# A change to a kernel

A Trainium2 kernel in raw Bass. Each change is traced through the code before it is run; then its result is given, and at the end why.

## The inputs

The reference program's inputs, by name, type and shape:

~~~text
x: float32 [4, 512, 512]
ctx_2048: float32 [4, 512, 512]
L0_ffn_attn_norm_w: float32 [512]
L0_ffn_q_w: float32 [2048, 512]
L0_ffn_k_w: float32 [512, 512]
L0_ffn_v_w: float32 [512, 512]
L0_ffn_o_w: float32 [512, 2048]
L0_ffn_q_norm_w: float32 [128]
L0_ffn_k_norm_w: float32 [128]
L0_ffn_ffn_norm_w: float32 [512]
L0_ffn_gate_w: float32 [8, 512]
L0_ffn_wg: float32 [8, 352, 512]
L0_ffn_wu: float32 [8, 352, 512]
L0_ffn_wd: float32 [8, 512, 352]
~~~

## The kernel

This version passes the check below. Parts that the changes do not touch are left out, as marked.

~~~python
import concourse.bass as bass
from concourse import mybir
from contextlib import ExitStack
F32 = mybir.dt.float32
F32R = mybir.dt.float32r
BF16 = mybir.dt.bfloat16
U32 = mybir.dt.uint32
I32 = mybir.dt.int32
ALU = mybir.AluOpType
ACT = mybir.ActivationFunctionType
AX = mybir.AxisListType
B, S, D = 4, 512, 512
P = 128
NT = B * S // P
TT = S // P
KC = D // P
HD = 128
HQ, HKV = 16, 4
G = HQ // HKV
E, I = 8, 352
# ... lines 21 to 28 left out
class Steps:
    def __init__(self, engine, sem, base=0):
        self.engine, self.sem, self.base, self.n = engine, sem, base, 0
    def done(self, ins):
        self.n += 1
        ins.then_inc(self.sem, 1)
    def wait(self):
        self.engine.wait_ge(self.sem, self.base + self.n)
    def chain(self, ins):
        self.done(ins)
        self.wait()
def wait_apart(engine, passed, sem, value):
    engine.wait_ge(sem, value)
    engine.sem_inc(passed, 1)
# ... lines 43 to 45 left out
    for _ in range(3):
# ... lines 47 to 56 left out
        hT_dram = nc.dram_tensor("hT_scratch", (B, P, 2 * KC * S), F32, kind="Internal").ap()
# ... lines 58 to 60 left out
            tokT = [moe.enter_context(nc.sbuf_tensor(f"tokT_{n}", [P, KC, B * S], F32R)) for n in ("hi", "lo")]
# ... lines 62 to 64 left out
def quant_projection(nc, x, ctxT, w_attn, ident_d, acc, ident, identb, x1_dram, hT_dram):
    with ExitStack() as ctx:
        def sb(name, shape, dt=F32):
            return ctx.enter_context(nc.sbuf_tensor(name, shape, dt))
        def sem(name):
            return ctx.enter_context(nc.semaphore(name))
# ... lines 71 to 96 left out
        hT = [sb(f"hT_{n}", [P, KC, S], F32R) for n in ("hi", "lo")]
# ... lines 98 to 100 left out
        const_in, ctx_in, x_in = sem("const_in"), [sem(f"ctx_in{i}") for i in range(B)], [sem(f"x_in{i}") for i in range(B)]
        identb_ready, ctx_colmax, ctx_max = sem("identb_ready"), sem("ctx_colmax"), sem("ctx_max")
        passed = sem("passed1")
# ... lines 104 to 164 left out
        def _(pe):
# ... lines 166 to 189 left out
        def _(dve):
            pre = Steps(dve, dve_step)
# ... lines 192 to 206 left out
            with dve.Fori(0, B) as b:
# ... lines 208 to 249 left out
                wait_apart(dve, passed, part_used, TT * KC * (b + 1))
# ... lines 251 to 259 left out
                nc.vector.tensor_scalar(var[:, :], var[:, :], 1e-6, None, ALU.add).then_inc(x1_ready, 1)
                dve.wait_ge(x1_ready, b + 1)
                rsqrt(nc, own.chain, rstd[:, :], var[:, :], t1[:, :], t2[:, :])
                for t in range(TT):
                    nc.vector.tensor_scalar(hn[:, t, :], acc[:, bass.ds(b * TT + t, 1), :].rearrange("p a d -> p (a d)"),
                                            rstd[:, t:t + 1], None, ALU.mult).then_inc(hn_ready, 1)
                for t in range(TT):
                    dve.wait_ge(hi_ready, TT * b + t + 1)
                    for k in range(KC):
                        last = nc.vector.scalar_tensor_tensor(hT[1][:, k, t * P:(t + 1) * P], trh[t % 2][:, k * P:(k + 1) * P],
                                                              wcol[:, k:k + 1], hT[0][:, k, t * P:(t + 1) * P].bitcast(F32),
                                                              ALU.mult, ALU.subtract)
# ... lines 272 to 278 stand in the diff
            return ctx.enter_context(nc.sbuf_tensor(name, shape, dt))
        def sem(name):
            return ctx.enter_context(nc.semaphore(name))
        CH = 512
        NCH, RING, QKV = 10, 5, 6
        R = G * HD + HD
        KEYS = [(q + 1) * P for q in range(TT)]
# ... lines 286 to 304 stand in the diff
        n1, n2 = sb("n1", [P, TT * (G + 1)]), sb("n2", [P, TT * (G + 1)])
        scale = [sb(f"scale{i}", [P, TT, G]) for i in range(2)]
        nscale = [sb(f"nscale{i}", [P, TT, G]) for i in range(2)]
        top, bias = sb("top", [P, G * TT]), sb("bias", [P, G * TT])
# ... lines 309 to 328 stand in the diff
        def wkv(i, k):
# ... lines 330 to 339 stand in the diff
            sp.dma_start(prob[0][:, 1024:1024 + P], mask_d).then_inc(const_in, 16)
            for s in range(QKV):
# ... lines 342 to 399 stand in the diff
                    pe.wait_ge(kv_rotated, FREE[kv_rotated] + TT * j + t)
# ... lines 401 to 411 stand in the diff
                if i == 0:
                    pe.wait_ge(k_ready, j + 1)
                pe.wait_ge(qk_lo, FREE[qk_lo] + (G + 1) * j + i)
                at = G * HD if i == 0 else (i - 1) * HD
# ... lines 416 to 588 stand in the diff
                n, at, heads, name = (bank[1][:, 0:HD], G * HD, 1, "k") if kv else (bank[0][:, :], 0, G, "q")
                src = n.rearrange("p (h d) -> p h d", h=heads)
                if kv:
                    dve.wait_ge(kv_squared, FREE[kv_squared] + TT * j + t + 1)
                else:
                    dve.wait_ge(q_squared, FREE[q_squared] + TT * j + t + 1)
                    dve.wait_ge(rope_added, FREE[rope_added] + TT * j + t - 1)
                o = r[:, t, at:at + heads * HD].rearrange("p (h d) -> p h d", h=heads)
                o2 = rot[t % 2][:, at:at + heads * HD].rearrange("p (h d) -> p h d", h=heads)
                H = HD // 2
                c, s = tab[name, "c"][:, t, :], tab[name, "s"][:, t, :]
                nc.vector.tensor_tensor(o, src, c.unsqueeze(1).broadcast_to([P, heads, HD]), ALU.mult)
                nc.vector.tensor_tensor(o2[:, :, 0:H], src[:, :, H:HD], s[:, 0:H].unsqueeze(1).broadcast_to([P, heads, H]), ALU.mult)
                last = nc.vector.tensor_tensor(o2[:, :, H:HD], src[:, :, 0:H], s[:, H:HD].unsqueeze(1).broadcast_to([P, heads, H]), ALU.mult)
                if not kv:
                    last.then_inc(q_rotated, 1)
            def rest_kv(j, b, t):
# ... lines 606 to 715 stand in the diff
            return ctx.enter_context(nc.sbuf_tensor(name, shape, dt))
        def sem(name):
            return ctx.enter_context(nc.semaphore(name))
        x1 = sb("x1", [P, NT, D])
        wcol = sb("wcol2", [P, KC])
        gate = sb("gate", [P, KC, P])
        gs = [sb(f"gate_{n}", [P, KC, P], F32R) for n in ("hi", "lo")]
# ... lines 723 to 730 left out
        prob, chosen, rank = sb("rprob", [P, NT, E]), sb("chosen", [P, NT, E]), sb("rank", [P, NT, E])
# ... lines 732 to 735 left out
        const_in, x1_in = sem("rconst_in"), sem("x1_in")
        squares, hn_ready, tr_done, tok_hi, tok_lo = sem("squares"), sem("rhn_ready"), sem("rtr_done"), sem("tok_hi"), sem("tok_lo")
        gate_split, logit_done, lt_ready, lt_tr, logit_ready = (sem(n) for n in ("gate_split", "logit_done", "lt_ready", "lt_tr", "logit_ready"))
        shifted, exped, x1_added, own_sem = sem("shifted"), sem("exped"), sem("x1_added"), sem("rown")
        block = ctx.enter_context(nc.Block())
        @block.sync
        def _(sp):
# ... lines 743 to 747 left out
        def _(pool):
# ... lines 749 to 755 left out
        def _(act):
            act.wait_ge(const_in, 48)
            with act.Fori(0, B) as b:
                for t in range(TT):
                    last = nc.scalar.activation(junk[:, :], acc[:, bass.ds(b * TT + t, 1), :].rearrange("p a d -> p (a d)"), ACT.Square,
                                                accum_out=ms[:, t:t + 1])
                    last.then_inc(squares, 1)
                    act.wait_ge(squares, TT * b + t + 1)
                for t in range(TT):
                    act.wait_ge(tr_done, TT * b + t + 1)
                    for k in range(KC):
                        last = nc.scalar.activation(tokT[0][:, k, bass.ds(b * S + t * P, P)], tr[t % 2][:, k * P:(k + 1) * P], ACT.Copy,
                                                    scale=wcol[:, k:k + 1])
# ... lines 769 to 774 left out
        def _(pe):
# ... lines 776 to 795 left out
        def _(dve):
            pre = Steps(dve, own_sem)
# ... lines 798 to 842 left out
CW = 768
NCW = 6
def experts(nc, wexp, acc, tokT, combine, out):
    with ExitStack() as ctx:
        def sb(name, shape, dt=F32):
            return ctx.enter_context(nc.sbuf_tensor(name, shape, dt))
        def sem(name):
            return ctx.enter_context(nc.semaphore(name))
        stage = [sb(f"wstage{i}", [P, CW]) for i in range(2)]
        w = [[sb(f"we{i}_{n}", [P, NCW * CW], F32R) for n in ("hi", "lo")] for i in range(2)]
        gated = [sb(f"gated{i}", [P, S]) for i in range(2)]
        h = [[sb(f"h{i}_{n}", [P, IC, S], F32R) for n in ("hi", "lo")] for i in range(2)]
        bank = [ctx.enter_context(nc.psum_tensor(f"ebank{i}", [P, S], F32)) for i in range(8)]
        DOWN = 4
        stage_in = [sem(f"wstage_in{i}") for i in range(2)]
        passed = sem("passed3")
        w_hi, w_split, up_done, silu_done, gate_done = sem("we_hi"), sem("we_split"), sem("up_done"), sem("silu_done"), sem("gate_done")
        h_hi, h_lo, down_done, added, stored = sem("h_hi"), sem("h_lo"), sem("down_done"), sem("added"), sem("stored")
        FREE = {w_split: 2, gate_done: 2, h_lo: 2, down_done: 17, added: 4}
# ... lines 862 to 870 left out
        def _(sp):
# ... lines 872 to 881 left out
        def _(pool):
            with pool.Fori(0, E // 2) as g:
                for i in range(2 * NCW):
# ... lines 885 to 888 left out
                    sl = slice(c * CW, (c + 1) * CW)
# ... lines 890 to 893 left out
        def _(pe):
# ... lines 895 to 927 left out
        def _(act):
# ... lines 929 to 940 left out
        def _(dve):
            def add(g, n, t):
# ... lines 943 to 947 left out
            for s in (w_split, gate_done, h_lo, added):
                dve.sem_inc(s, FREE[s])
            with dve.Fori(0, E // 2) as g:
                for n in range(STEPS):
                    for c, downs in enumerate(((0,), (1, 2), (3,))):
# ... lines 953 to 955 left out
                        nc.vector.tensor_tensor(o[:, :], bank[2 * (k0 % 2) + 1][:, :], o[:, :], ALU.mult).then_inc(gate_done, 1)
                        dve.wait_ge(h_hi, IC * STEPS * g + k0 + 1)
                        nc.vector.tensor_tensor(h[n % 2][1][:, c, :], o[:, :], h[n % 2][0][:, c, :].bitcast(F32), ALU.subtract).then_inc(h_lo, 1)
# ... lines 959 to 963 left out
def kernel(x, ctx_2048, L0_ffn_attn_norm_w, L0_ffn_q_w, L0_ffn_k_w, L0_ffn_v_w, L0_ffn_o_w, L0_ffn_q_norm_w, L0_ffn_k_norm_w,
           L0_ffn_ffn_norm_w, L0_ffn_gate_w, L0_ffn_wg, L0_ffn_wu, L0_ffn_wd):
    import numpy as np
    import concourse.bacc as bacc
    from concourse.bass_utils import run_bass_kernel_spmd
    f = np.float32
    qT = np.asarray(L0_ffn_q_w).reshape(HKV, G * HD, D).transpose(0, 2, 1)
# ... lines 971 to 981 stand in the diff
        padded[:, :, :I] = np.asarray(a).transpose(0, 2, 1)
        padded = padded.reshape(E, KC, P, IP).transpose(0, 2, 1, 3).reshape(E, P, 2, CW)
        wexp[:, 2 * n:2 * n + 2] = padded.transpose(0, 2, 1, 3)
    padded = np.zeros((E, IP, D), f)
    padded[:, :I] = np.asarray(L0_ffn_wd).transpose(0, 2, 1)
    padded = padded.reshape(E, IC, P, D).transpose(0, 2, 1, 3).reshape(E, P, 2, CW)
    wexp[:, 4:6] = padded.transpose(0, 2, 1, 3)
# ... lines 989 to 993 left out
    mask = np.where(np.arange(P)[None, :] > np.arange(P)[:, None], f(-1e30), f(0.0)).astype(f)
# ... lines 995 to 1007 left out
~~~

## The check

Each version is built for the chip and then run in the instruction-level simulator with its race detector on. The run must end, and the outputs must be finite and agree with the reference within bounds. A version can fail by a data race, a semaphore race, a deadlock, NaN or inf, wrong values, a read of memory that it has not written, or a refusal by the build. The simulator fills memory that was never written with NaN and refuses most reads of bytes that still belong to an earlier tile. The race detector takes semaphore waits and drains, with what follows from them, as order. Queue order serves between TensorE's matmuls and transposes, except in the row-tile case below; on another engine it does not order a compute instruction's write after an earlier compute instruction's read, whatever the distance. It also counts as data races, when nothing orders them, two engines on one PSUM bank and 32-partition quadrant, reads included; two matmuls from different row tiles of one tiling mode into one bank and quadrant; and two Pool instructions in which different Q7 cores both read or both write the same 16 partitions, the cores being counted from each operand's start partition. A wait on an engine's compute instruction covers its earlier compute instructions. Most reads of SBUF or PSUM bytes last written under another tensor's name are refused, padding included.

## Change 1, to the kernel above

~~~diff
--- before.py
+++ after.py
@@ -272,7 +272,10 @@
                     last.then_inc(lo_ready, 1)
                 assert own.n == per_batch, own.n
 LOOP1_STEPS = 75
-ATTN_STEPS = 120
+FILL = {(0, 1): [("q", 0)], (0, 3): [("q", 1)], (0, 4): [("kv", 0)],
+        (1, 1): [("kv", 1)], (1, 2): [("q", 2)], (1, 3): [("kv", 2), ("o", 0)],
+        (2, 1): [("q", 3)], (2, 2): [("kv", 3)], (2, 3): [("o", 1)], (2, 4): [("n", 0)],
+        (3, 1): [("o", 2)], (3, 2): [("t", 0)], (3, 3): [("o", 3), ("t", 1), ("t", 2), ("t", 3)], (3, 4): [("t", 4)]}
 def attention(nc, wqkvo, qn, kn, cos, sin, mask_d, acc, ident, identb, hT_dram):
     with ExitStack() as ctx:
         def sb(name, shape, dt=F32):
@@ -286,19 +289,18 @@
         P_AT = [sum(KEYS[:q]) for q in range(TT)]
         QS = [S - j * P for j in range(TT)]
         PT_AT = [sum(QS[:j]) for j in range(TT)]
-        hT = [sb(f"hTb{i}", [P, 2, KC, S], F32R) for i in range(2)]
+        hT = sb("hTb", [P, 2, KC, S], F32R)
         stage = [sb(f"stage{i}", [P, CH]) for i in range(RING)]
         w = [sb(f"w_{n}", [P, NCH * CH], F32R) for n in ("hi", "lo")]
         tab = {(n, f): sb(f"tab_{n}_{f}", [P, TT, HD]) for n in "qk" for f in "cs"}
-        sq = sb("sq", [P, R])
         rot = [sb(f"rot{i}", [P, R]) for i in range(2)]
         r = sb("r", [P, TT, R])
         qT = [sb(f"qT_{n}", [P, G, S], F32R) for n in ("hi", "lo")]
-        kT = [sb(f"kT_{n}", [P, S], F32R) for n in ("hi", "lo")]
+        kT = [[sb(f"kT{i}_{n}", [P, S], F32R) for n in ("hi", "lo")] for i in range(2)]
         v = [[sb(f"v{i}_{n}", [P, TT, HD], F32R) for n in ("hi", "lo")] for i in range(2)]
         prob = [sb(f"prob{i}", [P, sum(KEYS)]) for i in range(2)]
         pT = [sb(f"pT_{n}", [P, sum(QS)], F32R) for n in ("hi", "lo")]
-        aT = [sb(f"aT_{n}", [P, G, S], F32R) for n in ("hi", "lo")]
+        aT = [[sb(f"aT{i}_{n}", [P, G, S], F32R) for n in ("hi", "lo")] for i in range(2)]
         mask = sb("mask", [P, P], BF16)
         ssum = sb("ssum", [P, TT, G + 1])
         rn = sb("rn", [P, TT, G + 1])
@@ -309,20 +311,19 @@
         total, rtotal = sb("total", [P, G * TT]), sb("rtotal", [P, G * TT])
         bank = [ctx.enter_context(nc.psum_tensor(f"bank{i}", [P, S], F32)) for i in range(8)]
         TR, SC, PT, PV = 2, 3, 5, 7
-        const_in, passed, maskf_ready = sem("const_in2"), sem("passed2"), sem("maskf_ready")
-        ht_in = [sem(f"ht_in{i}") for i in range(2)]
+        const_in, ht_in, mask_ready = sem("const_in2"), sem("ht_in"), sem("mask_ready")
         stage_in = [sem(f"stage_in{i}") for i in range(RING)]
         w_hi, w_split = sem("w_hi"), sem("w_split")
         projq, projkv = sem("projq"), sem("projkv")
-        q_squared, kv_squared, ssum_ready = sem("q_squared"), sem("kv_squared"), sem("ssum_ready")
+        q_squared, kv_squared = sem("q_squared"), sem("kv_squared")
         q_rotated, kv_rotated, rope_added, k_ready = sem("q_rotated"), sem("kv_rotated"), sem("rope_added"), sem("k_ready")
         qk_tr, qk_hi, qk_lo = sem("qk_tr"), sem("qk_hi"), sem("qk_lo")
         scored, biased, exp_done, inverted, prob_ready = sem("scored"), sem("biased"), sem("exp_done"), sem("inverted"), sem("prob_ready")
         pt_tr, pt_hi, pt_lo, pv_step = sem("pt_tr"), sem("pt_hi"), sem("pt_lo"), sem("pv_step")
         at_hi, at_lo, o_done, o_added = sem("at_hi"), sem("at_lo"), sem("o_done"), sem("o_added")
         dve_own = sem("dve_own")
-        FREE = {exp_done: 2, pt_lo: 2, pv_step: 4, at_lo: 1, o_added: 1, o_done: 1, projkv: 1, q_rotated: 1, q_squared: 1,
-                kv_rotated: 1, kv_squared: 1, ssum_ready: 1, rope_added: 2, qk_lo: 1}
+        FREE = {exp_done: 2, pt_lo: 2, pv_step: 4, at_lo: 1, o_added: 8, o_done: 5, projkv: 1, projq: 1, q_rotated: 1,
+                q_squared: 1, kv_rotated: 1, kv_squared: 1, rope_added: 2, qk_lo: 1}
         block = ctx.enter_context(nc.Block())
         def wq(i, k):
             return w[i][:, k * CH:(k + 1) * CH]
@@ -330,10 +331,27 @@
             return w[i][:, G * CH + k * 2 * HD:G * CH + (k + 1) * 2 * HD]
         def wo(i, h):
             return w[i][:, (QKV + h) * CH:(QKV + h + 1) * CH]
+        def batches(engine, attend):
+            attend(0, 0, True, False)
+            with engine.Fori(0, HKV - 1) as g:
+                for b in range(1, B):
+                    attend(g, b, False, False)
+                attend(g + 1, 0, False, False)
+            for b in range(1, B):
+                attend(HKV - 1, b, False, b == B - 1)
+        def fill(h, place, handlers, first, last):
+            for kind, i in FILL.get((h, place), ()):
+                if kind in handlers and not (first and kind == "o") and not (last and kind != "o"):
+                    handlers[kind](i)
         @block.sync
         def _(sp):
             def load(g, c, slot):
-                sp.dma_start(stage[slot][:, :], wqkvo[bass.ds(g, 1), c, :, :].rearrange("g p n -> (g p) n")).then_inc(stage_in[slot], 16)
+                src = wqkvo[g, c, :, :] if isinstance(g, int) else wqkvo[bass.ds(g, 1), c, :, :].rearrange("g p n -> (g p) n")
+                sp.dma_start(stage[slot][:, :], src).then_inc(stage_in[slot], 16)
+            def load_group(g, chunks):
+                for i in chunks:
+                    sp.wait_ge(w_split, NCH * g + QKV + i - RING + 1)
+                    load(g if i < NCH - QKV else g + 1, (QKV + i) % NCH, (QKV + i) % RING)
             for i, (norm, table) in enumerate(((qn, cos), (kn, sin))):
                 sp.dma_start(prob[i][:, 0:HD], norm.rearrange("(a d) -> a d", a=1).broadcast_to([P, HD])).then_inc(const_in, 16)
                 sp.dma_start(prob[i][:, 256:256 + TT * HD // 2], table).then_inc(const_in, 16)
@@ -342,58 +360,43 @@
                 if s >= RING:
                     sp.wait_ge(w_split, s - RING + 1)
                 load(0, s, s % RING)
-            with sp.Fori(0, HKV) as g:
-                for i in range(NCH):
-                    c = (QKV + i) % NCH
-                    sp.wait_ge(w_split, NCH * g + QKV + i - RING + 1)
-                    load(g if i < NCH - QKV else g + 1, c, (QKV + i) % RING)
-            sp.wait_ge(w_split, NCH * HKV + QKV)
+            with sp.Fori(0, HKV - 1) as g:
+                load_group(g, range(NCH))
+            load_group(HKV - 1, range(NCH - QKV))
+            sp.wait_ge(w_split, NCH * HKV)
         @block.gpsimd
         def _(pool):
-            def split(seq, c, slot, nth):
-                wait_apart(pool, passed, stage_in[slot], 16 * nth)
-                nc.gpsimd.tensor_copy(w[0][:, c * CH:(c + 1) * CH], stage[slot][:, :]).then_inc(w_hi, 1)
-                pool.wait_ge(w_hi, seq + 1)
-                nc.gpsimd.tensor_tensor(w[1][:, c * CH:(c + 1) * CH], stage[slot][:, :], w[0][:, c * CH:(c + 1) * CH].bitcast(F32),
-                                        ALU.subtract).then_inc(w_split, 1)
             def add_rope(j, t):
                 pool.wait_ge(kv_rotated, FREE[kv_rotated] + TT * j + t + 1)
                 nc.gpsimd.tensor_tensor(r[:, t, :], r[:, t, :], rot[t % 2][:, :], ALU.add).then_inc(rope_added, 1)
-            def normalise(it, h, q):
-                wait_apart(pool, passed, inverted, 16 * it + 4 * h + q + 1)
-                p = prob[h % 2][:, P_AT[q]:P_AT[q] + KEYS[q]]
-                nc.gpsimd.tensor_scalar(p, p, rtotal[:, 4 * h + q:4 * h + q + 1], None, ALU.mult).then_inc(prob_ready, 1)
+            def split_lo(s, c):
+                pool.wait_ge(w_hi, s + 1)
+                sl = slice(c * CH, (c + 1) * CH)
+                nc.gpsimd.tensor_tensor(w[1][:, sl], stage[c % RING][:, :], w[0][:, sl].bitcast(F32),
+                                        ALU.subtract).then_inc(w_split, 1)
+            def attend(g, b, first, last):
+                it = 4 * g + b
+                for h in range(G):
+                    for place in (1, 2, 3, 4):
+                        fill(h, place, {"kv": lambda t: add_rope(it + 1, t)}, first, last)
+                if b == 0:
+                    for c in range(QKV, NCH):
+                        split_lo(NCH * g + c, c)
+                if b == 2 and not (isinstance(g, int) and g == HKV - 1):
+                    for c in range(QKV):
+                        split_lo(NCH * (g + 1) + c, c)
             pool.sem_inc(rope_added, FREE[rope_added])
-            for s in range(QKV):
-                split(s, s, s % RING, s // RING + 1)
-            with pool.Fori(0, HKV) as g:
-                for t in range(TT):
-                    add_rope(4 * g, t)
-                pool.wait_ge(o_done, FREE[o_done] + 4 * TT * g)
-                for i in range(NCH - QKV):
-                    s = QKV + i
-                    split(NCH * g + s, s, s % RING, 2 * g + s // RING + 1)
-                for b in range(B):
-                    it = 4 * g + b
-                    if b == B - 1:
-                        pool.wait_ge(projkv, FREE[projkv] + 4 * TT * (g + 1))
-                    for h in range(G):
-                        for q in range(3):
-                            normalise(it, h, q)
-                        if b < B - 1:
-                            add_rope(it + 1, h)
-                        normalise(it, h, 3)
-                        if b == B - 1:
-                            for c in (2 * h, 2 * h + 1):
-                                if c < QKV:
-                                    s = NCH + c
-                                    split(NCH * g + s, c, s % RING, 2 * g + s // RING + 1)
+            for c in range(QKV):
+                split_lo(c, c)
+            for t in range(TT):
+                add_rope(0, t)
+            batches(pool, attend)
         @block.tensor
         def _(pe):
             def project(g, b, t, kv):
                 j = 4 * g + b
                 if t == 0 and not kv:
-                    pe.wait_ge(ht_in[b % 2], 16 * (2 * g + b // 2 + 1))
+                    pe.wait_ge(ht_in, 16 * (j + 1))
                 if b == 0 and t == 0:
                     pe.wait_ge(w_split, NCH * g + (QKV if kv else G))
                 if kv:
@@ -401,11 +404,13 @@
                 else:
                     pe.wait_ge(q_rotated, FREE[q_rotated] + TT * j + t)
                 if t == 0:
-                    pe.wait_ge(o_added, FREE[o_added] + (TT * j if b == 0 else TT * (j - 1)))
+                    pe.wait_ge(o_added, TT * j)
+                if t == 3 and not kv:
+                    pe.wait_ge(o_added, (TT * j + 1))
                 o = bank[1][:, 0:2 * HD] if kv else bank[0][:, :]
                 for k in range(KC):
                     for n, (a, c) in enumerate(SPLITS):
-                        last = nc.tensor.matmul(o, hT[b % 2][:, a, k, t * P:(t + 1) * P], wkv(c, k) if kv else wq(c, k),
+                        last = nc.tensor.matmul(o, hT[:, a, k, t * P:(t + 1) * P], wkv(c, k) if kv else wq(c, k),
                                                 start=(k == 0 and n == 0), stop=(k == KC - 1 and n == 2))
                 last.then_inc(projkv if kv else projq, 1)
             def transpose_qk(j, i):
@@ -416,173 +421,181 @@
                 for t in range(TT):
                     last = nc.tensor.transpose(bank[TR][:, t * P:(t + 1) * P], r[:, t, at:at + HD], ident[:, :])
                 last.then_inc(qk_tr, 1)
-            def score(it, h, q):
+            def score(it, b, h, q):
                 if q == 0:
                     pe.wait_ge(qk_lo, FREE[qk_lo] + (G + 1) * it + h + 2)
                 pe.wait_ge(exp_done, FREE[exp_done] + 16 * it + 4 * h + q - 1)
                 o = bank[SC + q % 2]
                 for n, (a, c) in enumerate(SPLITS):
-                    nc.tensor.matmul(o[:, 0:KEYS[q]], qT[a][:, h, q * P:(q + 1) * P], kT[c][:, 0:KEYS[q]], start=(n == 0), stop=False)
+                    nc.tensor.matmul(o[:, 0:KEYS[q]], qT[a][:, h, q * P:(q + 1) * P], kT[b % 2][c][:, 0:KEYS[q]], start=(n == 0), stop=False)
                 nc.tensor.matmul(o[:, q * P:(q + 1) * P], identb[:, :], mask[:, :], start=False, stop=True).then_inc(scored, 1)
-            def transpose_p(it, h, j):
+            def transpose_p(s, h, j):
                 if j == 0:
-                    pe.wait_ge(prob_ready, 16 * it + 4 * h + TT)
-                pe.wait_ge(pt_lo, FREE[pt_lo] + 16 * it + 4 * h + j - 1)
+                    pe.wait_ge(prob_ready, 4 * s + TT)
+                pe.wait_ge(pt_lo, FREE[pt_lo] + 4 * s + j - 1)
                 for q in range(j, TT):
                     last = nc.tensor.transpose(bank[PT + j % 2][:, (q - j) * P:(q - j + 1) * P],
                                                prob[h % 2][:, P_AT[q] + j * P:P_AT[q] + (j + 1) * P], ident[:, :])
                 last.then_inc(pt_tr, 1)
-            def values(it, b, h, j):
+            def values(s, b, h, j):
                 if h == 0 and j == 0:
-                    pe.wait_ge(kv_rotated, FREE[kv_rotated] + TT * (it + 1))
+                    pe.wait_ge(kv_rotated, FREE[kv_rotated] + s + TT)
                 if j == 0:
-                    pe.wait_ge(at_lo, FREE[at_lo] + G * it + h)
-                pe.wait_ge(pt_lo, FREE[pt_lo] + 16 * it + 4 * h + j + 1)
+                    pe.wait_ge(at_lo, FREE[at_lo] + s)
+                pe.wait_ge(pt_lo, FREE[pt_lo] + 4 * s + j + 1)
                 for n, (a, c) in enumerate(SPLITS):
                     last = nc.tensor.matmul(bank[PV][:, j * P:S], v[b % 2][a][:, j, :], pT[c][:, PT_AT[j]:PT_AT[j] + QS[j]],
                                             start=(j == 0 and n == 0), stop=(j == TT - 1 and n == 2))
                 last.then_inc(pv_step, 1)
-            def output(g, b, t):
-                it = 4 * g + b
+            def output(g, b, t, projected):
+                o = 4 * g + b
                 if t == 0:
                     pe.wait_ge(w_split, NCH * (g + 1))
-                    pe.wait_ge(at_lo, FREE[at_lo] + G * (it + 1))
-                if t < 2 and b < B - 1:
-                    if t == 0:
-                        pe.wait_ge(q_rotated, FREE[q_rotated] + TT * (it + 2))
-                    else:
-                        pe.wait_ge(kv_rotated, FREE[kv_rotated] + TT * (it + 2))
-                pe.wait_ge(o_added, FREE[o_added] + TT * it + max(t - 1, 0))
+                    pe.wait_ge(at_lo, FREE[at_lo] + G * (o + 1))
+                if projected and t == 0:
+                    pe.wait_ge(q_rotated, FREE[q_rotated] + TT * (o + 2) + 3)
+                if projected and t == 1:
+                    pe.wait_ge(kv_rotated, FREE[kv_rotated] + TT * (o + 2) + 4)
+                if projected and t == 2:
+                    pe.wait_ge(q_rotated, FREE[q_rotated] + TT * (o + 2) + 4)
+                pe.wait_ge(o_added, FREE[o_added] + TT * o + max(t - 1, 0))
                 for h in range(G):
                     for n, (a, c) in enumerate(SPLITS):
-                        last = nc.tensor.matmul(bank[t % 2][:, :], aT[a][:, h, t * P:(t + 1) * P], wo(c, h),
+                        last = nc.tensor.matmul(bank[t % 2][:, :], aT[b % 2][a][:, h, t * P:(t + 1) * P], wo(c, h),
                                                 start=(h == 0 and n == 0), stop=(h == G - 1 and n == 2))
                 last.then_inc(o_done, 1)
+            def attend(g, b, first, last):
+                it = 4 * g + b
+                gn, bn = (g, b + 1) if b < B - 1 else (g + 1, 0)
+                gp, bp = (g, b - 1) if b else (g - 1, B - 1)
+                work = {"q": lambda t: project(gn, bn, t, False), "kv": lambda t: project(gn, bn, t, True),
+                        "o": lambda t: output(gp, bp, t, not last), "t": lambda i: transpose_qk(it + 1, i)}
+                for h in range(G):
+                    s, hp = G * it + h - 1, (h - 1) % G
+                    bv = b if h else b - 1
+                    before = not (first and h == 0)
+                    score(it, b, h, 0)
+                    score(it, b, h, 1)
+                    fill(h, 1, work, first, last)
+                    if before:
+                        transpose_p(s, hp, 0)
+                        transpose_p(s, hp, 1)
+                    score(it, b, h, 2)
+                    fill(h, 2, work, first, last)
+                    if before:
+                        values(s, bv, hp, 0)
+                        transpose_p(s, hp, 2)
+                        values(s, bv, hp, 1)
+                        transpose_p(s, hp, 3)
+                    score(it, b, h, 3)
+                    fill(h, 3, work, first, last)
+                    if before:
+                        values(s, bv, hp, 2)
+                        values(s, bv, hp, 3)
+                    fill(h, 4, work, first, last)
             pe.sem_inc(projkv, FREE[projkv])
+            pe.sem_inc(projq, FREE[projq])
             pe.sem_inc(o_done, FREE[o_done])
             pe.sem_inc(pv_step, FREE[pv_step])
-            pe.wait_ge(maskf_ready, 1)
-            with pe.Fori(0, HKV) as g:
-                for t in range(TT):
-                    project(g, 0, t, False)
-                    project(g, 0, t, True)
-                for i in range(G + 1):
-                    transpose_qk(4 * g, i)
-                for b in range(B):
-                    it, more = 4 * g + b, b < B - 1
-                    for h in range(G):
-                        score(it, h, 0)
-                        score(it, h, 1)
-                        if h:
-                            transpose_p(it, h - 1, 0)
-                            transpose_p(it, h - 1, 1)
-                        if more:
-                            project(g, b + 1, h, False)
-                        score(it, h, 2)
-                        if h:
-                            values(it, b, h - 1, 0)
-                            transpose_p(it, h - 1, 2)
-                            values(it, b, h - 1, 1)
-                            transpose_p(it, h - 1, 3)
-                        score(it, h, 3)
-                        if more:
-                            project(g, b + 1, h, True)
-                        if h:
-                            values(it, b, h - 1, 2)
-                            values(it, b, h - 1, 3)
-                    h = G - 1
-                    transpose_p(it, h, 0)
-                    transpose_p(it, h, 1)
-                    if more:
-                        transpose_qk(it + 1, 0)
-                    values(it, b, h, 0)
-                    transpose_p(it, h, 2)
-                    values(it, b, h, 1)
-                    transpose_p(it, h, 3)
-                    if more:
-                        transpose_qk(it + 1, 1)
-                    values(it, b, h, 2)
-                    values(it, b, h, 3)
-                    for t in range(TT):
-                        if more and t < G - 1:
-                            transpose_qk(it + 1, 2 + t)
-                        output(g, b, t)
+            pe.wait_ge(mask_ready, 1)
+            for t in range(TT):
+                project(0, 0, t, False)
+                project(0, 0, t, True)
+            for i in range(G + 1):
+                transpose_qk(0, i)
+            batches(pe, attend)
+            s = HQ * B - 1
+            for j in range(TT):
+                transpose_p(s, G - 1, j)
+                if j:
+                    values(s, B - 1, G - 1, j - 1)
+            values(s, B - 1, G - 1, TT - 1)
+            for t in range(TT):
+                output(HKV - 1, B - 1, t, False)
         @block.scalar
         def _(act):
-            def load_hT(bn, slot):
-                act.dma_start(hT[slot][:, :, :, :].rearrange("p a k n -> p (a k n)").bitcast(F32), hT_dram[bn]).then_inc(ht_in[slot], 16)
+            def load_hT(j, bn):
+                act.dma_start(hT[:, :, :, :].rearrange("p a k n -> p (a k n)").bitcast(F32), hT_dram[bn]).then_inc(ht_in, 16)
+            def split_hi(s, c, nth):
+                act.wait_ge(stage_in[c % RING], 16 * nth)
+                nc.scalar.activation(w[0][:, c * CH:(c + 1) * CH], stage[c % RING][:, :], ACT.Copy).then_inc(w_hi, 1)
             def square_q(j, t):
-                act.wait_ge(projq, TT * j + t + 1)
-                act.wait_ge(ssum_ready, FREE[ssum_ready] + TT * j + t)
-                nc.scalar.activation(sq[:, 0:G * HD], bank[0][:, :], ACT.Square).then_inc(q_squared, 1)
-            def square_kv(j, b, t):
+                act.wait_ge(projq, FREE[projq] + TT * j + t + 1)
+                act.wait_ge(rope_added, FREE[rope_added] + TT * j + t - 1)
+                for h in range(G):
+                    last = nc.scalar.activation(rot[t % 2][:, h * HD:(h + 1) * HD], bank[0][:, h * HD:(h + 1) * HD], ACT.Square,
+                                                accum_out=ssum[:, t, h:h + 1])
+                last.then_inc(q_squared, 1)
+            def square_kv(j, b, t, more):
                 act.wait_ge(projkv, FREE[projkv] + TT * j + t + 1)
                 nc.scalar.activation(v[b % 2][0][:, t, :], bank[1][:, HD:2 * HD], ACT.Copy)
-                nc.scalar.activation(sq[:, G * HD:R], bank[1][:, 0:HD], ACT.Square).then_inc(kv_squared, 1)
-                if t == TT - 1:
-                    load_hT((b + 2) % B, b % 2)
+                nc.scalar.activation(rot[t % 2][:, G * HD:R], bank[1][:, 0:HD], ACT.Square, accum_out=ssum[:, t, G:G + 1]).then_inc(kv_squared, 1)
+                if t == TT - 1 and more:
+                    load_hT(j + 1, (b + 1) % B)
             def exponentials(it, b, h, q):
                 act.wait_ge(biased, 16 * it + 4 * h + q + 1)
                 nc.scalar.activation(prob[h % 2][:, P_AT[q]:P_AT[q] + KEYS[q]], bank[SC + q % 2][:, 0:KEYS[q]], ACT.Exp,
                                      bias=bias[:, 4 * h + q:4 * h + q + 1], scale=scale[b % 2][:, q, h:h + 1],
                                      accum_out=total[:, 4 * h + q:4 * h + q + 1]).then_inc(exp_done, 1)
-            def hi_p(it, h, j):
-                act.wait_ge(pt_tr, 16 * it + 4 * h + j + 1)
-                act.wait_ge(pv_step, FREE[pv_step] + 16 * it + 4 * h + j - 3)
+            def hi_p(s, j):
+                act.wait_ge(pt_tr, 4 * s + j + 1)
+                act.wait_ge(pv_step, FREE[pv_step] + 4 * s + j - 3)
                 nc.scalar.activation(pT[0][:, PT_AT[j]:PT_AT[j] + QS[j]], bank[PT + j % 2][:, 0:QS[j]], ACT.Copy).then_inc(pt_hi, 1)
-            def hi_attn(it, h):
-                act.wait_ge(pv_step, FREE[pv_step] + 16 * it + 4 * h + 4)
+            def hi_attn(s, b, h):
+                act.wait_ge(pv_step, FREE[pv_step] + 4 * s + 4)
                 if h == 0:
-                    act.wait_ge(o_done, FREE[o_done] + TT * it)
-                nc.scalar.activation(aT[0][:, h, :], bank[PV][:, :], ACT.Copy).then_inc(at_hi, 1)
-            def hi_qk(j, i):
+                    act.wait_ge(o_done, FREE[o_done] + s - TT)
+                nc.scalar.activation(aT[b % 2][0][:, h, :], bank[PV][:, :], ACT.Copy).then_inc(at_hi, 1)
+            def hi_qk(j, bn, i):
                 act.wait_ge(qk_tr, (G + 1) * j + i + 1)
-                o = kT[0][:, :] if i == 0 else qT[0][:, i - 1, :]
+                o = kT[bn % 2][0][:, :] if i == 0 else qT[0][:, i - 1, :]
                 nc.scalar.activation(o, bank[TR][:, :], ACT.Copy).then_inc(qk_hi, 1)
+            def attend(g, b, first, last):
+                it, bn = 4 * g + b, (b + 1) % B
+                final = isinstance(g, int) and g == HKV - 1
+                work = {"q": lambda t: square_q(it + 1, t), "kv": lambda t: square_kv(it + 1, bn, t, not (final and b == 2)),
+                        "t": lambda i: hi_qk(it + 1, bn, i)}
+                for h in range(G):
+                    s, hp = G * it + h - 1, (h - 1) % G
+                    before = not (first and h == 0)
+                    exponentials(it, b, h, 0)
+                    exponentials(it, b, h, 1)
+                    fill(h, 1, work, first, last)
+                    if before:
+                        hi_p(s, 0)
+                        hi_p(s, 1)
+                    exponentials(it, b, h, 2)
+                    fill(h, 2, work, first, last)
+                    if before:
+                        hi_p(s, 2)
+                        hi_p(s, 3)
+                    exponentials(it, b, h, 3)
+                    fill(h, 3, work, first, last)
+                    if before:
+                        hi_attn(s, b if h else b - 1, hp)
+                    fill(h, 4, work, first, last)
+                if b == 0:
+                    act.wait_ge(o_done, FREE[o_done] + 4 * TT * g)
+                    for c in range(QKV, NCH):
+                        split_hi(NCH * g + c, c, 2 * g + c // RING + 1)
+                if b == 2 and not final:
+                    act.wait_ge(projkv, FREE[projkv] + 4 * TT * (g + 1))
+                    for c in range(QKV):
+                        split_hi(NCH * (g + 1) + c, c, 2 * (g + 1) + c // RING + 1)
             for s in (exp_done, q_squared, kv_squared):
                 act.sem_inc(s, FREE[s])
             load_hT(0, 0)
-            load_hT(1, 1)
-            with act.Fori(0, HKV) as g:
-                for t in range(TT):
-                    square_q(4 * g, t)
-                    square_kv(4 * g, 0, t)
-                for i in range(G + 1):
-                    hi_qk(4 * g, i)
-                for b in range(B):
-                    it, more = 4 * g + b, b < B - 1
-                    for h in range(G):
-                        exponentials(it, b, h, 0)
-                        exponentials(it, b, h, 1)
-                        if h:
-                            hi_p(it, h - 1, 0)
-                            hi_p(it, h - 1, 1)
-                        if more:
-                            square_q(it + 1, h)
-                        exponentials(it, b, h, 2)
-                        if h:
-                            hi_p(it, h - 1, 2)
-                            hi_p(it, h - 1, 3)
-                        exponentials(it, b, h, 3)
-                        if more:
-                            square_kv(it + 1, b + 1, h)
-                        if h:
-                            hi_attn(it, h - 1)
-                    h = G - 1
-                    hi_p(it, h, 0)
-                    hi_p(it, h, 1)
-                    if more:
-                        hi_qk(it + 1, 0)
-                    hi_p(it, h, 2)
-                    hi_p(it, h, 3)
-                    if more:
-                        hi_qk(it + 1, 1)
-                    hi_attn(it, h)
-                    if more:
-                        for i in range(2, G + 1):
-                            hi_qk(it + 1, i)
-            for slot in range(2):
-                act.wait_ge(ht_in[slot], 16 * (2 * HKV + 1))
+            for c in range(QKV):
+                split_hi(c, c, c // RING + 1)
+            for t in range(TT):
+                square_q(0, t)
+                square_kv(0, 0, t, True)
+            for i in range(G + 1):
+                hi_qk(0, 0, i)
+            batches(act, attend)
+            for j in range(TT):
+                hi_p(HQ * B - 1, j)
+            hi_attn(HQ * B - 1, B - 1, G - 1)
         @block.vector
         def _(dve):
             def rotate(j, t, kv):
@@ -606,110 +619,107 @@
                 rotate(j, t, True)
                 nc.vector.tensor_tensor(v[b % 2][1][:, t, :], bank[1][:, HD:2 * HD], v[b % 2][0][:, t, :].bitcast(F32),
                                         ALU.subtract).then_inc(kv_rotated, 1)
-                nc.vector.tensor_reduce(ssum[:, t, :], sq[:, :].rearrange("p (h d) -> p h d", d=HD), AX.X, ALU.add).then_inc(ssum_ready, 1)
             def finish_norms(j, b, own):
-                dve.wait_ge(ssum_ready, FREE[ssum_ready] + TT * (j + 1))
                 flat = ssum[:, :, :].rearrange("p t h -> p (t h)")
                 own.chain(nc.vector.tensor_scalar(flat, flat, 1.0 / HD, 1e-6, ALU.mult, ALU.add))
                 rsqrt(nc, own.chain, rn[:, :, :].rearrange("p t h -> p (t h)"), flat, n1[:, :], n2[:, :])
-                own.done(nc.vector.tensor_scalar(scale[b % 2][:, :, :], rn[:, :, 0:G], HD ** -0.5, None, ALU.mult))
-                own.done(nc.vector.tensor_scalar(nscale[b % 2][:, :, :], rn[:, :, 0:G], -HD ** -0.5, None, ALU.mult))
                 dve.wait_ge(rope_added, FREE[rope_added] + TT * (j + 1))
                 k = r[:, :, G * HD:R]
                 nc.vector.tensor_tensor(k, k, rn[:, :, G:G + 1].broadcast_to([P, TT, HD]), ALU.mult).then_inc(k_ready, 1)
+                own.done(nc.vector.tensor_scalar(scale[b % 2][:, :, :], rn[:, :, 0:G], HD ** -0.5, None, ALU.mult))
+                own.chain(nc.vector.tensor_scalar(nscale[b % 2][:, :, :], rn[:, :, 0:G], -HD ** -0.5, None, ALU.mult))
             def maxima(it, b, h, q, own):
                 n = 4 * h + q
                 dve.wait_ge(scored, 16 * it + n + 1)
-                if n == 0:
-                    own.wait()
                 own.chain(nc.vector.tensor_reduce(top[:, n:n + 1], bank[SC + q % 2][:, 0:KEYS[q]], AX.X, ALU.max))
                 nc.vector.tensor_tensor(bias[:, n:n + 1], top[:, n:n + 1], nscale[b % 2][:, q, h:h + 1], ALU.mult).then_inc(biased, 1)
-            def invert(it, h, q):
-                n = 4 * h + q
-                dve.wait_ge(exp_done, FREE[exp_done] + 16 * it + n + 1)
-                nc.vector.reciprocal(rtotal[:, n:n + 1], total[:, n:n + 1]).then_inc(inverted, 1)
-            def lo_p(it, h, j):
-                dve.wait_ge(pt_hi, 16 * it + 4 * h + j + 1)
+            def normalise(it, h, qs):
+                for q in qs:
+                    n = 4 * h + q
+                    dve.wait_ge(exp_done, FREE[exp_done] + 16 * it + n + 1)
+                    nc.vector.reciprocal(rtotal[:, n:n + 1], total[:, n:n + 1]).then_inc(inverted, 1)
+                for q in qs:
+                    n = 4 * h + q
+                    dve.wait_ge(inverted, 16 * it + n + 1)
+                    p = prob[h % 2][:, P_AT[q]:P_AT[q] + KEYS[q]]
+                    nc.vector.tensor_scalar(p, p, rtotal[:, n:n + 1], None, ALU.mult).then_inc(prob_ready, 1)
+            def lo_p(s, j):
+                dve.wait_ge(pt_hi, 4 * s + j + 1)
                 sl = slice(PT_AT[j], PT_AT[j] + QS[j])
                 nc.vector.tensor_tensor(pT[1][:, sl], bank[PT + j % 2][:, 0:QS[j]], pT[0][:, sl].bitcast(F32), ALU.subtract).then_inc(pt_lo, 1)
-            def lo_attn(it, h):
-                dve.wait_ge(at_hi, G * it + h + 1)
-                nc.vector.tensor_tensor(aT[1][:, h, :], bank[PV][:, :], aT[0][:, h, :].bitcast(F32), ALU.subtract).then_inc(at_lo, 1)
-            def lo_qk(j, i):
+            def lo_attn(s, b, h):
+                dve.wait_ge(at_hi, s + 1)
+                nc.vector.tensor_tensor(aT[b % 2][1][:, h, :], bank[PV][:, :], aT[b % 2][0][:, h, :].bitcast(F32), ALU.subtract).then_inc(at_lo, 1)
+            def lo_qk(j, bn, i):
                 dve.wait_ge(qk_hi, (G + 1) * j + i + 1)
-                hi, lo = (kT[0][:, :], kT[1][:, :]) if i == 0 else (qT[0][:, i - 1, :], qT[1][:, i - 1, :])
+                hi, lo = (kT[bn % 2][0][:, :], kT[bn % 2][1][:, :]) if i == 0 else (qT[0][:, i - 1, :], qT[1][:, i - 1, :])
                 nc.vector.tensor_tensor(lo, bank[TR][:, :], hi.bitcast(F32), ALU.subtract).then_inc(qk_lo, 1)
-            def add_output(it, b, t):
-                dve.wait_ge(o_done, FREE[o_done] + TT * it + t + 1)
+            def add_output(o, b, t):
+                dve.wait_ge(o_done, FREE[o_done] + TT * o + t + 1)
                 a = acc[:, b * TT + t, :]
                 nc.vector.tensor_tensor(a, bank[t % 2][:, :], a, ALU.add).then_inc(o_added, 1)
-            for s in (pt_lo, at_lo, o_added, q_rotated, kv_rotated, ssum_ready, qk_lo):
+            def attend(g, b, first, last):
+                it, bn = 4 * g + b, (b + 1) % B
+                own = Steps(dve, dve_own, pre.n + NORM_STEPS + (NORM_STEPS + 4 * G) * it)
+                work = {"q": lambda t: rotate(it + 1, t, False), "kv": lambda t: rest_kv(it + 1, bn, t),
+                        "o": lambda t: add_output(it - 1, (b - 1) % B, t), "t": lambda i: lo_qk(it + 1, bn, i),
+                        "n": lambda _: finish_norms(it + 1, bn, own)}
+                for h in range(G):
+                    s, hp = G * it + h - 1, (h - 1) % G
+                    before = not (first and h == 0)
+                    maxima(it, b, h, 0, own)
+                    maxima(it, b, h, 1, own)
+                    normalise(it, h, (0, 1))
+                    fill(h, 1, work, first, last)
+                    if before:
+                        lo_p(s, 0)
+                        lo_p(s, 1)
+                    maxima(it, b, h, 2, own)
+                    fill(h, 2, work, first, last)
+                    normalise(it, h, (2,))
+                    if before:
+                        lo_p(s, 2)
+                        lo_p(s, 3)
+                    maxima(it, b, h, 3, own)
+                    fill(h, 3, work, first, last)
+                    normalise(it, h, (3,))
+                    if before:
+                        lo_attn(s, b if h else b - 1, hp)
+                    fill(h, 4, work, first, last)
+                assert own.n == 4 * G + (0 if last else NORM_STEPS), own.n
+            for s in (pt_lo, at_lo, o_added, q_rotated, kv_rotated, qk_lo):
                 dve.sem_inc(s, FREE[s])
             pre = Steps(dve, dve_own)
-            if True:
-                H = HD // 2
-                wrow = {n: prob[i][:, 0:HD] for i, n in enumerate("qk")}
-                cs_t, sn_t = prob[0][:, 256:256 + TT * H], prob[1][:, 256:256 + TT * H]
-                maskf = prob[0][:, 1024:1024 + P]
-                dve.wait_ge(const_in, 16 * 5)
-                nc.vector.tensor_copy(mask[:, :], maskf).then_inc(maskf_ready, 1)
-                for n in "qk":
-                    for t in range(TT):
-                        c, s = cs_t[:, t * H:(t + 1) * H], sn_t[:, t * H:(t + 1) * H]
-                        for a in range(2):
-                            own_w, other_w = wrow[n][:, a * H:(a + 1) * H], wrow[n][:, (1 - a) * H:(2 - a) * H]
-                            pre.done(nc.vector.tensor_tensor(tab[n, "c"][:, t, a * H:(a + 1) * H], c, own_w, ALU.mult))
-                            pre.done(nc.vector.scalar_tensor_tensor(tab[n, "s"][:, t, a * H:(a + 1) * H], s, 1.0 if a else -1.0, other_w,
-                                                                    ALU.mult, ALU.mult))
-                pre.wait()
-            with dve.Fori(0, HKV) as g:
-                own = Steps(dve, dve_own, pre.n + g * ATTN_STEPS)
-                for t in range(TT):
-                    rotate(4 * g, t, False)
-                    rest_kv(4 * g, 0, t)
-                finish_norms(4 * g, 0, own)
-                for i in range(G + 1):
-                    lo_qk(4 * g, i)
-                for b in range(B):
-                    it, more = 4 * g + b, b < B - 1
-                    for h in range(G):
-                        maxima(it, b, h, 0, own)
-                        maxima(it, b, h, 1, own)
-                        if h:
-                            lo_p(it, h - 1, 0)
-                            lo_p(it, h - 1, 1)
-                        invert(it, h, 0)
-                        invert(it, h, 1)
-                        if more:
-                            rotate(it + 1, h, False)
-                        maxima(it, b, h, 2, own)
-                        if h:
-                            lo_p(it, h - 1, 2)
-                            lo_p(it, h - 1, 3)
-                        invert(it, h, 2)
-                        maxima(it, b, h, 3, own)
-                        if more:
-                            rest_kv(it + 1, b + 1, h)
-                        invert(it, h, 3)
-                        if h:
-                            lo_attn(it, h - 1)
-                    h = G - 1
-                    if more:
-                        finish_norms(it + 1, b + 1, own)
-                    lo_p(it, h, 0)
-                    lo_p(it, h, 1)
-                    if more:
-                        lo_qk(it + 1, 0)
-                    lo_p(it, h, 2)
-                    lo_p(it, h, 3)
-                    if more:
-                        lo_qk(it + 1, 1)
-                    lo_attn(it, h)
-                    for t in range(TT):
-                        if more and t < G - 1:
-                            lo_qk(it + 1, 2 + t)
-                        add_output(it, b, t)
-                assert own.n == ATTN_STEPS, own.n
+            H = HD // 2
+            wrow = {n: prob[i][:, 0:HD] for i, n in enumerate("qk")}
+            cs_t, sn_t = prob[0][:, 256:256 + TT * H], prob[1][:, 256:256 + TT * H]
+            dve.wait_ge(const_in, 16 * 5)
+            nc.vector.tensor_copy(mask[:, :], prob[0][:, 1024:1024 + P]).then_inc(mask_ready, 1)
+            for n in "qk":
+                for t in range(TT):
+                    c, s = cs_t[:, t * H:(t + 1) * H], sn_t[:, t * H:(t + 1) * H]
+                    for a in range(2):
+                        own_w, other_w = wrow[n][:, a * H:(a + 1) * H], wrow[n][:, (1 - a) * H:(2 - a) * H]
+                        pre.done(nc.vector.tensor_tensor(tab[n, "c"][:, t, a * H:(a + 1) * H], c, own_w, ALU.mult))
+                        pre.done(nc.vector.scalar_tensor_tensor(tab[n, "s"][:, t, a * H:(a + 1) * H], s, 1.0 if a else -1.0, other_w,
+                                                                ALU.mult, ALU.mult))
+            pre.wait()
+            for t in range(TT):
+                rotate(0, t, False)
+                rest_kv(0, 0, t)
+            norms0 = Steps(dve, dve_own, pre.n)
+            finish_norms(0, 0, norms0)
+            assert norms0.n == NORM_STEPS, norms0.n
+            for i in range(G + 1):
+                lo_qk(0, 0, i)
+            batches(dve, attend)
+            s = HQ * B - 1
+            for j in range(TT):
+                lo_p(s, j)
+            lo_attn(s, B - 1, G - 1)
+            for t in range(TT):
+                add_output(HKV * B - 1, B - 1, t)
+NORM_STEPS = 14
 def router(nc, w_ffn, gateT, ranklow_d, acc, ident, tokT, combine, x1_dram):
     with ExitStack() as ctx:
         def sb(name, shape, dt=F32):
@@ -971,11 +981,11 @@
     kT = np.asarray(L0_ffn_k_w).reshape(HKV, HD, D).transpose(0, 2, 1)
     vT = np.asarray(L0_ffn_v_w).reshape(HKV, HD, D).transpose(0, 2, 1)
     oT = np.asarray(L0_ffn_o_w).T.reshape(HKV, G, HD, D)
-    wqkvo = np.zeros((HKV + 1, 10, P, 512), f)
-    wqkvo[:HKV, 0:4] = qT.reshape(HKV, KC, P, 512)
+    wqkvo = np.zeros((HKV, 10, P, 512), f)
+    wqkvo[:, 0:4] = qT.reshape(HKV, KC, P, 512)
     kv = np.concatenate([kT, vT], axis=2).reshape(HKV, 2, 2, P, 2 * HD)
-    wqkvo[:HKV, 4:6] = kv.transpose(0, 1, 3, 2, 4).reshape(HKV, 2, P, 512)
-    wqkvo[:HKV, 6:10] = oT
+    wqkvo[:, 4:6] = kv.transpose(0, 1, 3, 2, 4).reshape(HKV, 2, P, 512)
+    wqkvo[:, 6:10] = oT
     wexp = np.zeros((E, NCW, P, CW), f)
     for n, a in enumerate((L0_ffn_wg, L0_ffn_wu)):
         padded = np.zeros((E, D, IP), f)
~~~

### Trace

1. Hunks in order.
   - `FILL` table replaces `ATTN_STEPS`: places of q, kv, o, n, t work.
   - Buffers: `hT` single instead of two, `sq` dropped, `kT` and `aT` doubled.
   - Semaphores: `ht_in` single, `ssum_ready` and `passed` gone, `FREE` has o_added 8, o_done 5, projq 1.
   - sync: `load_group`, no load past group 3.
   - Pool: only `add_rope` and `split_lo`; hi splits move to ACT, normalise to DVE.
   - PE: software pipeline across heads and batches, banks 0, 1, 2, 3/4, 5/6, 7.
   - ACT: squares with `accum_out` into `ssum`, scratch in `rot`; hT loads.
   - DVE: `attend`, `finish_norms` reordered, `NORM_STEPS`.
   - host: `wqkvo` has HKV groups.

2. Space. hT one 2*4*512*4 = 16 KiB freed; sq 640*4 = 2.5 KiB freed; kT adds 4 KiB; aT adds 2*4*512*4 = 16 KiB. Growth is 1.5 KiB. Per partition in attention: hT 16, stage 10, w 40, tab 8, rot 5, r 10, qT 16, kT 8, v 8, prob 2*1280*4 = 10, pT 10, aT 32: 173 KiB. Outside: `acc` 16*512*4 = 32 KiB, ident 0.5, identb 0.25: 205.75 KiB. Mask 0.25 gives 206 KiB. Smalls: ssum, rn, n1, n2 80 B each, scale and nscale 4*64, top, bias, total, rtotal 4*64: 832 B. Sum: 206 KiB + 832 B = 211776 B; the limit is about 208 KiB. It fits by about 1.2 KiB, unless unseen outer tensors are larger. `tokT` is entered in the later `moe` stack, on line 61. The space closes.

3. Loop shape. `attend(g + 1, 0)` in a Fori with g 0..2 gives (1,0), (2,0), (3,0). Then b 1..3 at group 3. Iterations run 0..15 in order. Inside the Fori, `isinstance(g, int)` is false, so splits run for b == 2 with g = 0..2: groups 1..3. Group 3 b == 2 is skipped. b == 0: chunks 6..9 for groups 0..3. Total w_split 6+4*4+3*6 = 40 = NCH*4, matching the sync tail.

4. Projection FILL. q0 at (0,1), q1 (0,3), kv0 (0,4), kv1 (1,1), q2 (1,2), kv2,o0 (1,3), q3 (2,1), kv3 (2,2), o1 (2,3), n (2,4), o2 (3,1), t0 (3,2), o3,t1,t2,t3 (3,3), t4 (3,4). Bank 0: q0, q1, q2, o0, q3, o2. Bank 1: kv0, kv1, kv2, kv3, o1, o3. Bank 0 order: o0 comes after q2 and before q3. Bank 1: kv2, kv3, o1, o3.

5. Waits for those banks, iteration it, j = it+1, o = it-1. q_rotated FREE 1. `output` t=0 waits 1 + 4(o+2) + 3 = 1+4j+3: q2 rotated. Right. t=1 waits kv 1+4j+4: kv3. t=2: q 1+4j+4: q3. o3 on bank 1: o_added 8+4o+2 = o1 added. o2: o_added 8+4o+1 = o0 added. q3 waits o_added 4j+1 = 4(o+2)+1 = 8+4o+1: o0 added. t==0 projection waits 4j = 8+4o-4... = 8+4(o-... ) j=o+2, so 4j = 8+4o: outputs o-1 all added. Good for bank 0 (o2 previous) and bank 1 (o3 previous). q1 and others are covered by queue order. For j=0, q3 waits 1 ≤ 8; j=1, q3 waits 5 ≤ 8 with no o work. Fine.

6. ACT reads bank 0 in `square_q` while PE moves on: `rotate` waits q_squared, and PE waits q_rotated, so transitive. `project` kv wait is in a left line, 400-ish, `kv_rotated` FREE+TT*j+t shown. Good.

7. hT single. `load_hT(j+1)` after square_kv t=3 of j, having waited projkv 1+4j+4. q3 precedes kv3 in PE order, so all hT reads are complete. ht_in: load 0 then one per j up to 15 : more is false only for final b==2, j=15. For (0,0) True loads 1. PE waits 16(j+1). One DMA in flight at a time? Load j+1 is issued after kv3 of j, which waited for load j. Clean. hT_dram index (b+1)%B: square_kv passes bn of j, next batch is bn+1. Right. Is the index static; hT_dram written in an earlier block; as before.

8. Weights. ACT split_hi for chunks 0..5 of the next group at b==2 end: waits projkv 1+16(g+1). it=4g+2 fills projections of j=4g+3, so the count reached after it is 1+4(4g+4). Holds; PE order covers projq. Chunks 6..9 at b==0 end wait o_done 5+16g... FREE 5 + 16g. Outputs of the previous group: in it=4g the output o=4g-1 is filled, completing 4*(4g) = 16g, plus 5. OK. Is PE blocked before this? Output of o=4g occurs in it 4g+1 with `w_split` ≥ 10(g+1); Pool produces after ACT. Fine. Project in it=4g+3 for group g+1 waits w_split 10(g+1)+4: made at end of it 4g+2. Fine. w_hi WAR by Pool: w_split lo write w[1] after w_hi, which ACT did after PE's completion; order transitive. ACT overwrites w[0] chunk previously read by Pool's split_lo: stage_in wait for this chunk's load follows sp's w_split ≥ value. For c=0, group 1: seq s=10 load waits w_split 10+... : s=QKV+i, wait s-4, so previous s-5 done. w[0] c=0 read by Pool at seq 0, covered.

9. Stage slots. c%RING for chunk seq 10g+c equals (seq)%5. load_group: (6+i)%5. nth = 2g + c//5+1. Seq/5 +1 matches. Sync load index for i≥4: group g+1. Tail loads 36..39. stage_in multiple increments: load s+5 on slot waits w_split ≥ s+1, which follows ACT's w_hi, but ACT's stage_in wait precedes it; the race detector sees order through w_hi and w_split. The first loads: s=5 waits 1. Fine. Pool reads `stage` without waiting stage_in, ordered by ACT wait then w_hi. Initial loading: does any semaphore rise with Pool w_hi waits late? Counts are monotone; fine.

10. rot as square scratch. square_q(j,t) writes rot[t%2][0:512]; waits rope_added 2+4j+t-1: add of t-2 of j done. That add read rot[t%2]. Also DVE's q rotate write is preceded by q_squared, and DVE waits rope_added 2+4j+t-1. square_kv writes rot[t%2][512:640] with no wait of rope_added itself, but ACT order: square_q(t) came earlier with this wait. kv0 at (0,4) follows q0, q1. Same engine as the waiter. But q1, q0 precede kv0: q2 (1,2) after kv1 (1,1): q2 waits rope_added 2+4j+1 = add 0 done, which needs kv0 rotated: before. q3 waits add 1: needs kv1 rotated, earlier. No deadlock. Could ACT's write q2 to rot[0] hit the add for t=0? It waits for it. q_squared vs DVE rewrite: q rotation for t=1 writes rot[1] after its squares. Fine. Same-engine WAW inside: DVE writes then Pool reads then ACT writes: ordered.

11. ssum. ACT writes ssum[:, t, :] for j. Earlier reads: finish_norms of j-1 on DVE at it-1 (2,4). Does ACT wait on something after it? n(j-1) runs in it-1; ACT's exponentials of it wait biased, after. Ordered. For j=1: norms0 precedes. DVE in finish_norms reads ssum after kv_squared and q_squared waits: rotate q3 waits q_squared t=3, and kv3. Covers all. In ACT, ssum[:, t, h] distinct columns; fine.

12. `finish_norms` rewrites `scale[b%2]`, last read by it-1's exps: ordered through normalise. DVE in-place on r k part waits rope_added 2+4(j+1). k_ready inc; scale and nscale unordered to rn reads are chain waited. nscale read by maxima next iteration after `own.chain`. Steps 14: the old 120 = 4*norm + 64 gives norm 14. Base: pre.n+14+30*it; own chain. Within attend, maxima counts then norms at (2,4): own.n total 30. Last: fill "n" skipped, 16. Good. Is bias read by exponentials WAR for the next it? DVE waited exp_done. Same for `top`.

13. r and qT. r for j=it+1 is written by rotate in it, at t 0: previous readers are transposes of r for it, done in it-1 (3,3),(3,4). DVE lo_qk waits qk_hi; ordered. qT for it+1 is written by t1.. at (3,3) during it: `qT[0][:, i-1]` by ACT. Scores of it head 3 read qT[:, 3]: q=3 score precedes at (3,3) with t1..t3 writing heads 0..2, and t4 writes head 3 in (3,4), after. ACT's hi t1 waits qk_tr, a PE instruction later than score(3,3). Ordered. t0 writes kT[bn%2], double. Good. kT[b%2] readers two iterations ago are done.

14. transpose bank 2: qk_lo wait 1+5j+i; k_ready wait j+1: n at DVE (2,4), PE t0 at (3,2). q rotation adds: PE i>0 reads q part of r, ordered by k_ready. DVE order at (3,2): lo_qk waits qk_hi: PE does values/transposes after. PE t0 needs nothing later. At (3,3): o3,t1,t2,t3 on PE: t1 waits lo t0; t2 waits lo t1; DVE runs fill (3,3) after maxima(3), before normalise(3); ACT runs hi t after exp(3). ACT exp(3) needs biased, given. DVE o3 needs PE o_done. PE o3 needs o_added for o1. No loop. PE t1 waits nothing from DVE's normalise.

15. Prob, pv deadlock check. PE at head h: scores 0,1, fill, transpose_p(s,0..1) wait prob_ready 4s+4, DVE gives at the previous head end. transpose_p j=1 waits pt_lo 2+4s+0. fine: FREE 2. transpose_p j=2 waits lo 0, j=3 waits lo 1; DVE lo 0,1 after normalise(0,1) and fill1. Score q=2 waits exp_done 2+..+1 = exp 0. But bank 3 for score 2 also read by maxima, preceding exp. DVE normalise(2) waits exp 2: ACT exp 2 comes after hi_p 0,1, which need pt_tr 0,1. PE supplies. ACT hi_p(2), after fill2, wants pt_tr of j=2: PE after values 0, needs pt_lo 0: DVE done before. DVE maxima 3 needs score 3, PE after transpose 3. Fine. hi_p(j) waits pv_step 4+4s+j-3: previous s value j+... value(s-1, j) is number 4(s-1)+j+1 = 4s+j-3. Good. prob[h%2] overwritten by exp at head h+2: read by transpose head h in head h+1 section; ACT exp after hi_p of it. Ordered; prob[h] exp q=0 at head h+2, ACT waited pt_tr j=3. Good.

16. values: v[b%2] with bv. h=0,b=0 → bv = -1, (-1)%2 = 1, matches b=3. kv_rotated wait 1+s+4 at hp==0: s=4it', so 1+4(it'+1). Good. v overwrites: ACT square_kv(it+1) for bn at (0,4) writes v[bn%2], which values(it-1, head 3) read in head 0 places 2-3 before. ACT hi_attn at the end of head 0 waited pv_step for all; kv0 in place 4 follows. Good: that is why kv0 sits there. DVE's lo v: waits kv_squared, ordered. For first, no earlier use.

17. aT[b%2]: hi_attn head 0 of iteration k waits o_done 5+s-4 = 1+4k... s=4k: 4k+1 = 5+4(k-1): outputs up to k-2 done. aT slot k-2. It executes in it=k at head 1 end. Output k-2 was filled in it=k-1. Good; output k-1 runs in it=k using the other slot. Output o0 at (1,3) waits at_lo 1+4(o+1): heads all of it-1, last done by DVE at (0) before fill 4. Good. b if h else b-1 gives aT[(-1)%2] = aT[1] fine; PE output aT[bp%2].

18. Bank 7: values j=0 waits at_lo 1+s: previous lo done. Values accumulate across fills on other banks; each has own start. `o_added` on DVE: acc[:, b*TT+t] with (b-1)%B; next add to the same acc is ordered by same engine, in-place RAW without wait? acc add at group g+1 vs g: many waits between, e.g. dve waits k_ready? The DVE waits on PE instructions that waited o_added. Ordered. First adds: acc from previous function, as before.

19. last: 'o' with last still runs; `not last` false removes projection waits. But then output(14, t=0) uses bank 0 after project(15, q3): q3 rotated? o0 at it=15: o_added wait 8+56. Bank 0 q3 of j=15 read by DVE; PE qk_tr waited k_ready afterwards in it 14. Ordered. Final outputs similar via o_added: t=0 waits 8+60, t=1 waits 8+60. Bank 0 last held o2 of 14, bank 1 o3, all covered by 68. Good. `t` fill last: skipped on all engines, since kind != "o".

20. rtotal/ total: DVE normalise reciprocal in, `total` overwritten next it by ACT after biased; ordered since maxima of next it follows inverted waits. prob setup tables: exp writes prob[0] later than pre.wait and biased. rotate's o_added wait none. ACT split_hi initially after load. semaphores pre-increment: projq by pe, o_done, pv_step; projq wait on ACT FREE+..; `rope_added` by pool. pt_lo by dve. kv_squared by act. Each FREE key has an incrementer.

21. Semaphore count in PE's `k_ready` etc. fine. The old drain of ht_in at exit is gone, because no load is left outstanding. `inverted` and `x` wait on one engine. `wait_apart` removal: ACT waits stage_in directly, where the earlier code interposed `passed` on Pool. `wait_apart` adds an increment after a wait, likely serving a wait whose value repeats within an engine; ACT here has w_hi increments after each. A DMA increment for a later load is ordered behind w_split, itself behind the wait. Pool's ordering holds.

22. ht_in: load_hT's wait by PE; next increment is issued by ACT after projkv, which PE's matmul increments after its wait. Closed.

23. Forecast: no fault found. The riskiest new accesses are ACT's squares into `rot`, closed by `act.wait_ge(rope_added, FREE[rope_added] + TT * j + t - 1)`, and v reuse at (0, 4), closed by `hi_attn`'s pv_step wait. Space, at about 1.2 KiB spare, is the thinnest margin.

Verdict before the run: it passes the check (chance of passing: 77 in 100).

### Result

The version passed the check.

## Why change 1 passed

A near version failed with a data race:

~~~text
RaceCondition: Single-core race (core 0)
WRITE(v0_hi) without proper synchronization with prior op READ(v0_hi) which is PE instruction #599, but this WRITE is only synchronized with PE instructions through #597.
Prior Instruction I-1796 :  PE Matmult out=[dt.float32@bank7_set:[[512, 128], [1, 512]]] in=[dt.float32r@pT_lo_set:[[1280, 128], [1, 512]], dt.float32r@v0_hi_set:[[512, 128], [1, 128]]] start_tensor_calc=False stop_tensor_calc=False tile_size=(128, 128) tile_position=(0, 0) 
[cut]
~~~

From that version to this one:

~~~diff
--- before.py
+++ after.py
@@ -273,5 +273,5 @@
                 assert own.n == per_batch, own.n
 LOOP1_STEPS = 75
-FILL = {(0, 1): [("q", 0)], (0, 2): [("kv", 0)], (0, 3): [("q", 1)],
+FILL = {(0, 1): [("q", 0)], (0, 3): [("q", 1)], (0, 4): [("kv", 0)],
         (1, 1): [("kv", 1)], (1, 2): [("q", 2)], (1, 3): [("kv", 2), ("o", 0)],
         (2, 1): [("q", 3)], (2, 2): [("kv", 3)], (2, 3): [("o", 1)], (2, 4): [("n", 0)],
@@ -378,5 +378,5 @@
                 it = 4 * g + b
                 for h in range(G):
-                    for place in (1, 2, 3):
+                    for place in (1, 2, 3, 4):
                         fill(h, place, {"kv": lambda t: add_rope(it + 1, t)}, first, last)
                 if b == 0:
~~~

The easiest place to break is the slot `v[b % 2]`. During iteration it, `square_kv(it+1, bn, 0, …)` has ACT write `v[bn % 2][0][:, 0, :]`. That slot is also the one that `values(s, b - 1, 3, 0)` still reads for iteration it-1, since b+1 and b-1 have the same parity. Those reads stand in head 0 of iteration it, between PE's place 2 and place 4.

`(0, 4): [("kv", 0)]` puts the write after `hi_attn(s, b if h else b - 1, hp)` on ACT. `hi_attn` waits `FREE[pv_step] + 4 * s + 4`; with s = 4*it - 1 this is 4 + 16*it, which requires all four value steps of that head. A wait on PE's instruction covers its earlier ones (a rule of the check), so the reads are finished.

The near version had `(0, 2): [("kv", 0)]`. There PE issues the kv0 projection just before `values(…, 0)`, and ACT's wait on `projkv` covers only PE work through the projection. The message fits: the write of `v0_hi` is ordered through #597, while #599, a matmul into `bank7` over 512 columns with `v0_hi`, reads it. Full width on bank 7 is j = 0. The writer is cut from the message, so ACT's Copy in `square_kv`, and #597 as the end of the projection, are likely. Pool's added place 4 only makes it run `add_rope` for the moved entry.

On a chip. No chip run of this version is shown, and a pass in the simulator leaves that open.

The trace in hindsight. The forecast was right. Step 16 decided it: it found the reuse of `v` between iterations it-1 and it+1, and named `hi_attn`'s wait and the place (0, 4), which is exactly what the near version's message bears out. Step 13 is false in one detail: "done in it-1 (3,3),(3,4)" omits `("t", 0)` at (3, 2), which reads the k columns of `r`; it is also earlier, so the ordering stands. Step 2 rests on the unprinted declarations of `acc`, `ident` and `identb`; the pass settles that the version fits, not the exact spare bytes. Step 6 rests on the kv wait `pe.wait_ge(kv_rotated, FREE[kv_rotated] + TT * j + t)`, which is printed in the kernel, and step 21 guesses at the purpose of `wait_apart`. Step 18's example is wrong: DVE increments `k_ready` and PE waits for it, so DVE never waits on it; the step's other reason, DVE's waits on PE instructions that follow PE's `o_added` waits, carries the order. The pass settles for the check the doubts over deadlock, the single `hT` and ACT's direct `stage_in` waits.

To carry over. When a software pipeline moves the previous iteration's last reads of a double-buffered tensor into the next iteration, check that the prefetch write into that slot comes after a wait that covers the last read, not merely after the wait for its own producer.
